# A change to a kernel

A Trainium2 kernel in Tile. Each change is traced through the code before it is run; then its result is given, and at the end why.

## The inputs

From the reference program:

~~~python
kernel_name = 'mk_adj_seq_d1_adj_256_870abe'
def setup_inputs(seed: int = 0):
    np.random.seed(seed)
    _w = jnp.asarray
    def _rec_inputs():
        import jax
        import jax.numpy as jnp
        _gk = jax.random.key(seed)
        x = -9.806e-05 + 1 * jax.random.normal(jax.random.fold_in(_gk, 1), (16, 1024, 256), jnp.float32)
        _a = jax.random.bernoulli(jax.random.fold_in(_gk, 2), 0.00390625, (1024, 1024))
        _a = jnp.logical_or(_a, jnp.swapaxes(_a, -1, -2))
        _a = jnp.logical_or(_a, jnp.eye(1024, dtype=bool))
        _af = _a.astype(jnp.float32)
        _af = _af * jax.random.uniform(jax.random.fold_in(_gk, 3), (1024, 1024), jnp.float32, 0.05, 0.189921)
        adj = _af
        return x, adj
    x, adj = _rec_inputs()
    def _L0_gnn_setup():
        import jax, jax.numpy as jnp
        import numpy as np
        B, C, D = (16, 128, 256)
        key = jax.random.key(seed)
        ks = jax.random.split(key, 12)
        s = 0.05
        return {'h_t': jax.random.normal(ks[0], (B, C, D), jnp.float32), 'A_a': jax.random.normal(ks[1], (C, C), jnp.float32) * s, 'A_m': jax.random.normal(ks[2], (C, C), jnp.float32) * s, 'W1': jax.random.normal(ks[3], (2 * D, D), jnp.float32) * s, 'b1': jax.random.normal(ks[4], (D,), jnp.float32) * s, 'W2': jax.random.normal(ks[5], (D, 1), jnp.float32) * s, 'b2': jax.random.normal(ks[6], (1,), jnp.float32) * s, 'Wa': jax.random.normal(ks[7], (D, D), jnp.float32) * s, 'ba': jax.random.normal(ks[8], (D,), jnp.float32) * s, 'Wm': jax.random.normal(ks[9], (D, D), jnp.float32) * s, 'bm': jax.random.normal(ks[10], (D,), jnp.float32) * s, 'beta1': jnp.float32(1.0), 'beta2': jnp.float32(1.0), 'beta3': jnp.float32(1.0)}
    _L0_gnn_all = _L0_gnn_setup()
    _L0_gnn_in = {k: v for k, v in _L0_gnn_all.items() if k in ('W1', 'b1', 'W2', 'b2', 'Wa', 'ba', 'Wm', 'bm', 'beta1', 'beta2', 'beta3', )}
    del _L0_gnn_all
    return {
        "x": x,
        "adj": adj,
        "L0_gnn_W1": _L0_gnn_in["W1"],
        "L0_gnn_b1": _L0_gnn_in["b1"],
        "L0_gnn_W2": _L0_gnn_in["W2"],
        "L0_gnn_b2": _L0_gnn_in["b2"],
        "L0_gnn_Wa": _L0_gnn_in["Wa"],
        "L0_gnn_ba": _L0_gnn_in["ba"],
        "L0_gnn_Wm": _L0_gnn_in["Wm"],
        "L0_gnn_bm": _L0_gnn_in["bm"],
        "L0_gnn_beta1": _L0_gnn_in["beta1"],
        "L0_gnn_beta2": _L0_gnn_in["beta2"],
        "L0_gnn_beta3": _L0_gnn_in["beta3"],
    }
~~~

## The kernel

This version passes the check below.

~~~python
from contextlib import ExitStack
import concourse.bass as bass
import concourse.tile as tile
from concourse import bass_isa, mybir
from concourse._compat import with_exitstack
FP = mybir.dt.float32
FR = mybir.dt.float32r
I32 = mybir.dt.int32
AF = mybir.ActivationFunctionType
ALU = mybir.AluOpType
AX = mybir.AxisListType
P = 128
@with_exitstack
def kernel_body(
    ctx: ExitStack,
    tc: tile.TileContext,
    x: bass.AP,
    xT: bass.AP,
    adj: bass.AP,
    adjT: bass.AP,
    W1: bass.AP,
    b1: bass.AP,
    W2: bass.AP,
    b2: bass.AP,
    Wa: bass.AP,
    ba: bass.AP,
    Wm: bass.AP,
    bm: bass.AP,
    beta1: bass.AP,
    beta2: bass.AP,
    beta3: bass.AP,
    out: bass.AP,
):
    nc = tc.nc
    B, N, D = x.shape
    NT = N // P
    DC = D // P
    GB = 4
    NG = B // GB
    GD = GB * D
    W = 64
    NW = P // W
    TW = 5
    E = TW * P
    S = 24
    U = W // 2
    V = 16
    FROM = [0, 11, 24, 37, 48]
    NEW = [0] + [v + V for v in FROM[:-1]]
    RC = 5 + S
    BIG = float(N * N)
    assert D == 256 and DC == 2 and NW == 2 and S % 8 == 0 and FROM[-1] + V == W and len(FROM) == TW
    const = ctx.enter_context(tc.tile_pool(name="const", bufs=1))
    dram = ctx.enter_context(tc.tile_pool(name="dram", bufs=1, space=bass.MemoryType.DRAM))
    table = [dram.tile([N, 2 * GD], FP, name=f"table{g}") for g in range(NG)]
    adj_flat = adjT.rearrange("v (u one) -> (v u) one", one=1)
    x_rows = x.rearrange("b n d -> n b d")
    xT_rows = xT.rearrange("b (c p) n -> p (b c) n", p=P)
    def load_rows(src, n, name, engine=nc.scalar, at_=None):
        t = const.tile([P, n], FP, name=name) if at_ is None else at_
        engine.dma_start(t, bass.AP(tensor=src.tensor, offset=src.offset, ap=[[0, P], [1, n]]))
        return t
    def load_weights(src, name, engine=nc.scalar):
        t = const.tile([P, DC, D], FP, name=name)
        engine.dma_start(t, src.rearrange("(c p) k -> p c k", p=P))
        return t
    w_u = load_weights(W1[0:D], "w_u")
    def fixed(shape, name, dt=FP):
        return const.tile(shape, dt, name=name)
    ones = fixed([P, 2], "ones")
    nc.vector.memset(ones[:, 0:1], 1.0)
    nc.vector.memset(ones[:, 1:2], -1.0)
    nc.scalar.activation(fixed([P, 2], "gated"), ones, AF.Sigmoid)
    ukey = fixed([P, N], "ukey")
    nc.vector.tensor_tensor_scan(ukey, ones[:, 0:1].to_broadcast([P, N]), ones[:, 1:2].to_broadcast([P, N]),
                                 float(N + 1), ALU.mult, ALU.add)
    upto = fixed([P, E], "upto")
    nc.vector.tensor_scalar(upto, ukey[:, :E], -1.0, float(N), ALU.mult, ALU.add)
    rows32 = fixed([P, 32], "rows32")
    nc.vector.transpose(rows32, upto[:, :32])
    row = rows32[:, 0:1]
    for q in range(1, P // 32):
        sl = slice(32 * q, 32 * q + 32)
        nc.vector.tensor_scalar(row[sl], row[sl], float(32 * q), None, ALU.add)
    late = fixed([P, 1], "late")
    nc.vector.tensor_scalar(late, row, float(W), None, ALU.is_ge)
    soon = fixed([P, 1], "soon")
    nc.vector.tensor_scalar(soon, row, float(W), None, ALU.is_lt)
    inw = fixed([P, 1], "inw")
    nc.vector.scalar_tensor_tensor(inw, late, -float(W), row, ALU.mult, ALU.add)
    bounds = fixed([P, 2, TW], "bounds")
    for j in range(TW):
        nc.gpsimd.memset(bounds[:, 0, j:j + 1], float(NEW[j]))
        nc.gpsimd.memset(bounds[:, 1, j:j + 1], float(FROM[j]))
    reached = fixed([P, TW], "reached")
    nc.vector.tensor_scalar(reached, bounds[:, 0, :], inw, None, ALU.is_le)
    start_ = fixed([P, TW], "start_")
    nc.vector.tensor_scalar(start_, upto[:, :TW], float(P), BIG, ALU.mult, ALU.add)
    nc.vector.tensor_tensor(start_, start_, reached, ALU.mult)
    nc.vector.tensor_scalar(start_, start_, -BIG, None, ALU.add)
    until = fixed([P, 1], "until")
    nc.vector.tensor_scalar(bounds[:, 1, :], bounds[:, 1, :], inw, None, ALU.is_le, ALU.add, accum_out=until)
    nc.vector.tensor_scalar(until, until, float(P), None, ALU.mult)
    place = fixed([P, TW, V], "place")
    for j in range(TW):
        nc.gpsimd.tensor_copy(place[:, j, :], upto[:, FROM[j]:FROM[j] + V])
    ident = fixed([P, P], "ident")
    nc.vector.tensor_scalar(ident, upto[:, :P], row, None, ALU.is_equal)
    slot, nth = fixed([P, E], "slot"), upto[:, :S]
    for j in range(TW):
        for half in range(2):
            nc.gpsimd.tensor_copy(
                slot[:, j * P + half * W:j * P + half * W + W].rearrange("p (e f g) -> p e f g", e=2, f=8),
                upto[:, j * P:(j + 1) * P].rearrange("p (e g half f) -> p half e f g", e=2, g=4, half=2)[:, half ^ j % 2])
    spot = fixed([P, 2], "spot")
    before = fixed([P, P], "before")
    for j in range(2):
        nc.vector.scalar_tensor_tensor(before, slot[:, j * P:(j + 1) * P], float(-j * P), ident, ALU.add, ALU.mult,
                                       accum_out=spot[:, j:j + 1])
    nc.vector.tensor_scalar(before, upto[:, :P], row, None, ALU.is_gt)
    nc.vector.tensor_scalar(before[:, W:], before[:, W:], late, None, ALU.mult)
    slot_of = fixed([P, NW, TW], "slot_of")
    for j in range(2):
        nc.vector.tensor_scalar(slot_of[:, 0, j::2], upto[:, j:TW:2], float(P), spot[:, j:j + 1], ALU.mult, ALU.add)
    nc.vector.tensor_copy(slot_of[:, 1, :], slot_of[:, 0, :])
    unit = fixed([P, P], "unit", FR)
    nc.vector.tensor_scalar(unit, upto[:, :P], 0.0, None, ALU.is_ge)
    edge = fixed([P, 1], "edge")
    nc.vector.tensor_scalar(edge, inw, 0.0, None, ALU.is_equal)
    def spread(parts, v):
        nc.vector.tensor_copy(parts, v)
        nc.vector.tensor_tensor(parts[W:], v[W:], parts[W:].bitcast(FP), ALU.subtract)
        nc.vector.tensor_scalar(parts, parts.bitcast(FP), edge, None, ALU.mult)
    b1_p = fixed([P, D], "b1_p", FR)
    bias_p = fixed([P, D], "bias_p", FR)
    uidx = const.tile([P, NT * NW, TW], I32, name="uidx")
    vidx = const.tile([P, NT * NW, TW], I32, name="vidx")
    val = const.tile([P, NT * NW, TW], FP, name="val")
    onehot = const.tile([P, NT * NW, TW, V], mybir.dt.bfloat16, name="onehot")
    whose = const.tile([P, NT * NW, E], mybir.dt.uint8, name="whose")
    thr = const.tile([P, NT], FP, name="thr")
    rest = const.tile([P, NT], FP, name="rest")
    nc.gpsimd.memset(val, 0.0)
    turns = const.tile([P, NT + 1], I32, name="turns")
    main = ctx.enter_context(ExitStack())
    gat = main.enter_context(tc.tile_pool(name="gat", bufs=1))
    one = main.enter_context(tc.tile_pool(name="one", bufs=1))
    big = main.enter_context(tc.tile_pool(name="big", bufs=2))
    hts = main.enter_context(tc.tile_pool(name="hts", bufs=1))
    wk = main.enter_context(tc.tile_pool(name="wk", bufs=3))
    lst = ExitStack()
    lists_done = lst.close
    lst = lst.enter_context(tc.tile_pool(name="lst", bufs=1))
    psc = main.enter_context(tc.tile_pool(name="psc", bufs=2, space=bass.MemoryType.PSUM))
    psa = main.enter_context(tc.tile_pool(name="psa", bufs=1, space=bass.MemoryType.PSUM))
    psm = main.enter_context(tc.tile_pool(name="psm", bufs=3, space=bass.MemoryType.PSUM))
    def small(name):
        return psm.tile([P, 512], FP, name="misc")
    def aside(vt):
        return psc.tile([P, GD], FP, name="pc") if vt < EARLY - 1 else small("pl")
    NF = 8
    at_slot, free = {}, list(range(NF))
    EARLY = 4
    fetched = []
    for i in range(NF):
        fetched.append(gat.tile([P, 2 * GD], FP, name=f"fetched{i}"))
    for unset in (fetched[NF - 3][:, :GD], fetched[NF - 2], fetched[NF - 1][:, GD:]):
        nc.gpsimd.memset(unset, 0.0)
    def lists(vt):
        key = fetched[vt + 1][:, :N] if vt < EARLY else lst.tile([P, N], FP, name="key", bufs=1)
        (nc.sync if vt < EARLY else nc.gpsimd).dma_start(key, adjT[vt * P:(vt + 1) * P, :])
        yield "load"
        R = lst.tile([P, RC], FP, name="R", bufs=4)
        top = R[:, 5:5 + S]
        count = lst.tile([P, 1], FP, name="count", bufs=4)
        unread = whose[:, vt * NW:(vt + 1) * NW, :].rearrange("p w e -> p (w e)")[:, :N]
        for c in range(0, N, N if vt < EARLY else N // 2):
            c = slice(c, c + (N if vt < EARLY else N // 2))
            nc.vector.scalar_tensor_tensor(key[:, c], key[:, c], 0.0, ukey[:, c], ALU.not_equal, ALU.mult)
            yield "op"
        yield "slot"
        nc.scalar.activation(unread, key, AF.Sign, accum_out=count)
        yield "cut"
        cand = lst.tile([P, N // P, 8], FP, name="cand", bufs=2)
        for c in range(N // P):
            nc.vector.max(cand[:, c, :], key[:, c * P:(c + 1) * P])
            if c < N // P - 1:
                yield "op"
        yield "cut"
        cut = lst.tile([P, 1], FP, name="cut", bufs=2)
        nc.vector.tensor_reduce(cut, cand[:, :, 7], AX.X, ALU.max)
        yield "op"
        keys = cand.rearrange("p c e -> p (c e)")
        nc.vector.scalar_tensor_tensor(keys, keys, cut, keys, ALU.is_ge, ALU.mult)
        yield "op"
        for s in range(0, S, 8):
            nc.vector.max(top[:, s:s + 8], keys)
            yield "op"
            if s + 8 < S:
                nc.vector.scalar_tensor_tensor(keys, keys, top[:, s + 7:s + 8], keys, ALU.is_lt, ALU.mult)
                yield "op"
        used = lst.tile([P, S], FP, name="used", bufs=4)
        nc.vector.tensor_scalar(used, top, 0.0, None, ALU.is_gt, ALU.add, accum_out=R[:, 0:1])
        yield "op"
        nc.vector.tensor_scalar(R[:, 2:3], row, float(N), float(vt * P * N), ALU.mult, ALU.add)
        yield "op"
        nc.vector.memset(R[:, 3:4], 1.0)
        yield "op"
        nc.vector.tensor_copy(R[:, 4:5], inw)
        yield "op"
        ahead_ = lst.tile([P, TW], FP, name="ahead", bufs=4)
        nc.vector.tensor_scalar(ahead_, reached, R[:, 0:1], None, ALU.mult)
        yield "step"
        pw = aside(vt)
        nc.tensor.matmul(pw[:, :TW], before, ahead_, start=True, stop=True)
        yield "wait"
        first = R[:, 1:2]
        from_ = lst.tile([P, TW], FP, name="from", bufs=4)
        nc.vector.tensor_tensor(from_, pw[:, :TW], start_, ALU.add)
        yield "op"
        nc.vector.tensor_reduce(first, from_, AX.X, ALU.max)
        yield "op"
        held = lst.tile([P, 1], FP, name="held", bufs=4)
        nc.vector.tensor_scalar(held, first, -1.0, until, ALU.mult, ALU.add)
        yield "op"
        nc.vector.tensor_scalar(held, held, 0.0, R[:, 0:1], ALU.max, ALU.min)
        yield "op"
        nc.vector.tensor_tensor(R[:, 0:1], held, first, ALU.add)
        yield "op"
        nc.vector.tensor_tensor(rest[:, vt:vt + 1], count, held, ALU.subtract)
        yield "cut"
        mark = lst.tile([P, E], FP, name="made", bufs=1)
        nc.vector.tensor_scalar(mark, slot, R[:, 0:1], None, ALU.is_lt)
        yield "op"
        none = lst.tile([P, 1], FP, name="none", bufs=4)
        nc.vector.tensor_scalar(none, held, 0.0, float(N + 1), ALU.is_equal, ALU.mult)
        yield "op"
        nc.vector.tensor_scalar(held, held, -1.0, None, ALU.add)
        yield "op"
        nc.vector.scalar_tensor_tensor(mark, slot, first, mark, ALU.is_ge, ALU.mult)
        yield "op"
        last = lst.tile([P, 1], FP, name="last", bufs=4)
        nc.vector.scalar_tensor_tensor(used, nth, held, top, ALU.is_equal, ALU.mult, accum_out=last)
        yield "op"
        nc.vector.tensor_tensor(thr[:, vt:vt + 1], last, none, ALU.add)
        yield "op"
        RR = lst.tile([P, NW, RC], FP, name="RR", bufs=2)
        few = lst.tile([P, E], mybir.dt.uint8, name="few", bufs=2)
        yield "slot"
        for w, mine in enumerate((soon, late)):
            nc.vector.tensor_scalar(RR[:, w, :], R, mine, None, ALU.mult)
        yield "step"
        nc.gpsimd.tensor_copy(few, mark)
        for w in range(NW):
            for h in range(2):
                nc.gpsimd.dma_start(whose[h * W:(h + 1) * W, vt * NW + w, :], few[w * W:(w + 1) * W])
        pe = aside(vt)
        for j in range(TW):
            nc.tensor.matmul(pe[:, j * NW * RC:(j + 1) * NW * RC], mark[:, j * P:(j + 1) * P],
                             RR.rearrange("p w r -> p (w r)"), start=True, stop=True)
        M = NW * TW
        L = lst.tile([P, M, RC], FP, name="L", bufs=2)
        nc.scalar.copy(L.rearrange("p (w j) r -> p w j r", w=NW),
                       pe[:, :M * RC].rearrange("p (j w r) -> p w j r", w=NW, r=RC))
        yield "wait"
        s_of = lst.tile([P, M], FP, name="s_of", bufs=2)
        nc.vector.tensor_tensor(s_of, slot_of.rearrange("p w j -> p (w j)"), L[:, :, 1], ALU.subtract)
        yield "op"
        eq = lst.tile([P, M, S], FP, name="eq", bufs=1)
        nc.vector.tensor_tensor(eq, nth.unsqueeze(1).to_broadcast([P, M, S]),
                                s_of.unsqueeze(2).to_broadcast([P, M, S]), ALU.is_equal)
        yield "op"
        nc.vector.tensor_tensor(eq, eq, L[:, :, 5:], ALU.mult)
        yield "op"
        k_of = lst.tile([P, M], FP, name="k_of", bufs=2)
        nc.vector.tensor_reduce(k_of, eq, AX.X, ALU.add)
        yield "op"
        sl = slice(vt * NW, (vt + 1) * NW)
        nc.vector.tensor_scalar(uidx[:, sl].rearrange("p w j -> p (w j)"), k_of, -1.0, float(N), ALU.mult, ALU.add)
        yield "op"
        nc.vector.tensor_tensor(k_of, L[:, :, 2], k_of, ALU.subtract)
        yield "op"
        nc.vector.scalar_tensor_tensor(k_of, L[:, :, 3], -BIG, k_of, ALU.mult, ALU.add)
        yield "op"
        nc.vector.tensor_scalar(vidx[:, sl].rearrange("p w j -> p (w j)"), k_of, BIG + N, None, ALU.add)
        yield "op"
        wanted.extend((i, j) for i in range(vt * NW, (vt + 1) * NW) for j in range(TW))
        yield "cut"
        col = L.rearrange("p (w j) r -> p w j r", w=NW)
        nc.vector.tensor_tensor(
            onehot[:, sl], place.unsqueeze(1).to_broadcast([P, NW, TW, V]),
            col[:, :, :, 4:5].to_broadcast([P, NW, TW, V]), ALU.is_equal)
    wanted = []
    def fetch_val(n):
        for i, j in wanted[:n]:
            nc.gpsimd.indirect_dma_start(
                out=val[:, i, j:j + 1], out_offset=None, in_=adj_flat,
                in_offset=bass.IndirectOffsetOnAxis(ap=vidx[:, i, j:j + 1], axis=0),
                bounds_check=N * N - 1, oob_is_err=False)
        del wanted[:n]
    longest = const.tile([P, NT], FP, name="longest")
    def count_rest():
        most = const.tile([P, 1], FP, name="most")
        nc.vector.tensor_reduce(most, longest, AX.X, ALU.max)
        nc.vector.tensor_copy(turns[:, :NT], longest)
        nc.vector.tensor_copy(turns[:, NT:], most)
    due = {}
    def after(step, f):
        due.setdefault(step, []).append(f)
    FIRST = 6
    order = [(g, vt) for some in (range(FIRST), range(FIRST, NT)) for g in range(2) for vt in some]
    again = [(g, vt) for g in range(2) for vt in range(FIRST, NT)]
    order += [(g, vt) for g in range(2, NG) for vt in range(NT)]
    hTs = {}
    NH = NT + 2
    def hT_places(pool, n, first=0):
        return [pool.tile([P, GB, DC, P], FP, name=f"hT{first + i}") for i in range(n)]
    hT_free = hT_places(hts, NH)
    def drop_hT(k, step=None):
        t = hTs.pop(k)
        if step is None:
            hT_free.append(t)
        else:
            after(step, lambda: hT_free.append(t))
    def load_hT(k, engine=nc.sync):
        g, nt = k
        hTs[k] = hT_free.pop(0)
        engine.dma_start(hTs[k].rearrange("p b c n -> p (b c) n"),
                         xT_rows[:, g * GB * DC:(g + 1) * GB * DC, nt * P:(nt + 1) * P])
    def load_halves(k, step):
        g, nt = k
        t = hTs[k] = hT_free.pop(0)
        for i in range(2):
            sl = slice(i * W, (i + 1) * W)
            after(step + i, lambda sl=sl: nc.gpsimd.dma_start(
                t[sl].rearrange("p b c n -> p (b c) n"),
                xT_rows[sl, g * GB * DC:(g + 1) * GB * DC, nt * P:(nt + 1) * P]))
    def copy_h(k, engine=nc.scalar):
        g, nt = k
        engine.dma_start(table[g][nt * P:(nt + 1) * P, GD:].rearrange("n (b d) -> n b d", b=GB),
                            x_rows[nt * P:(nt + 1) * P, g * GB:(g + 1) * GB, :])
    def half_product(p, hT, wt, h, begun):
        for bb in range(2):
            for i in range(DC):
                nc.tensor.matmul(p[:, bb * D:(bb + 1) * D], hT[:, 2 * h + bb, i, :], wt[:, i, :],
                                 start=(i == 0 and not begun), stop=(i == DC - 1), skip_group_check=begun)
    def add_row(p, parts):
        nc.tensor.matmul(p, unit, parts.unsqueeze(1).to_broadcast([P, 2, D]),
                         start=True, stop=False, skip_group_check=True)
    behind = []
    def copied(step, t, p):
        if step >= ROOM and step % T in BEHIND:
            behind.append((t, p))
        else:
            nc.scalar.copy(t, p)
    def rows(k, tab=None):
        g, nt = k
        for h in range(2):
            step = yield
            c = slice(2 * h * D, (2 * h + 2) * D)
            p = small("p")
            half_product(p, hTs[k], w_u, h, False)
            t = big.tile([P, 2 * D], FP, name=f"tab{h}") if tab is None else tab[:, c]
            copied(step, t, p)
            if h == 1 and k in again:
                drop_hT(k, step + 1 if tab is None else None)
            if tab is None:
                after(step + 1, lambda t=t, c=c: nc.sync.dma_start(table[g][nt * P:(nt + 1) * P, c], t))
        if tab is not None:
            after(step + 1, lambda: nc.sync.dma_start(table[g][nt * P:(nt + 1) * P, :GD], tab))
    cuts = {}
    def halves(k):
        X = cuts[k] = [big.tile([P, GD], FR, name="X", bufs=3)]
        low = one.tile([P, GD], FP, name="low")
        for h in range(2):
            step = yield
            c = slice(2 * h * D, (2 * h + 2) * D)
            p = small("p")
            add_row(p, b1_p)
            half_product(p, hTs[order[k]], w_v, h, True)
            nc.scalar.copy(X[0][:, c], p)
            nc.scalar.copy(low[:, c], p)
        after(step + (2 if k else 1), lambda: nc.vector.tensor_tensor(low, low, X[0].bitcast(FP), ALU.subtract))
        step = yield
        X.append(big.tile([P, GD], FR, name="X", bufs=3))
        copied(step, X[1][W:], X[0][W:].bitcast(FP))
        for w in range(NW):
            step = yield
            copied(step, X[w][(1 - w) * W:(2 - w) * W], low[w * W:(w + 1) * W])
    engines = mybir.EngineType
    main.enter_context(tc.manual_schedule(
        engines={engines.PE, engines.DVE, engines.Activation, engines.Pool, engines.SP}))
    def do(step):
        for f in due.pop(step, ()):
            f()
    def go(gen, step):
        try:
            gen.send(step)
        except StopIteration:
            pass
    T = TW * NW
    BS = NG * NT
    EVS = 3
    ROOM, MORE, LISTS, AHEAD = 10, 3, 110, 14
    BEHIND = (5, 6, 7, 8)
    def where(n):
        k, s = divmod(n, T)
        w, j = divmod(s, TW)
        return k, *order[k], w, j
    def fetch(n):
        k, g, vt, w, j = where(n)
        at_slot[n] = free.pop(0)
        nc.gpsimd.indirect_dma_start(
            out=fetched[at_slot[n]], out_offset=None, in_=table[g],
            in_offset=bass.IndirectOffsetOnAxis(ap=uidx[:, vt * NW + w, j:j + 1], axis=0),
            bounds_check=N - 1, oob_is_err=False)
    def whole(pieces):
        return (said for said in pieces if said not in ("op", "slot"))
    made = [whole(lists(vt)) if vt < EARLY else lists(vt) for vt in range(NT)]
    turn = [(g, vt) for g in range(2) for vt in (*range(FIRST, NT), *range(FIRST))]
    tabs = [fetched[0][:, :GD], fetched[NF - 1][:, :GD], *(f[:, GD:] for f in fetched)]
    for i in range(NT):
        load_hT(turn[i])
        if i in (0, 1, 3, 5):
            next(made[(i + 1) // 2])
    w_v = load_weights(W1[D:2 * D], "w_v", nc.sync)
    spare_ = hT_free.pop(0)
    spare = spare_.rearrange("p b c n -> p b (c n)")
    b1_b = load_rows(b1, D, "b1_b", nc.sync, spare[:, 0])
    w2_b = load_rows(W2, D, "w2_b", nc.sync)
    b2_b = load_rows(b2, 1, "b2_b", nc.sync)
    COPIES = 2
    for i in range(COPIES):
        copy_h(turn[i], nc.sync)
    script = ("r r 0 0", "r r 1 0 0", "r r 1", "r 0 0", "r r 1", "0 2 r 1", "0 0 r r", "1 2 r 1", "v r r 2", "r 1 3",
              "h 2 1 1", "h 2 2 3 u", "2 f 2 2 w h h h", "k m 3 w 3 3 3")
    marks, pcs, accs, evs, hbs, LTs, lefts = {}, {}, {}, {}, {}, {}, {}
    def load_mark(q):
        marks[q] = big.tile([P, E], FR, name="mark")
        nc.scalar.copy(marks[q], whose[:, order[q // NW][1] * NW + q % NW, :])
    def warm(times):
        acc = psa.tile([P, 2, D], FP, name="acc")
        for i in range(times):
            nc.tensor.matmul(acc, unit, b1_p.unsqueeze(1).to_broadcast([P, 2, D]), start=True, stop=True)
    m = 0
    piece = None
    parts = halves(0)
    for t, turns_ in enumerate(script):
        step = t - 100
        do(step)
        for c in turns_.split():
            if c == "r":
                if m % 2 == 0:
                    piece = rows(turn[m // 2], tabs[m // 2] if m // 2 < len(tabs) else None)
                    next(piece)
                go(piece, step)
                if m % 2 == 0 and m // 2 + COPIES < NT:
                    copy_h(turn[m // 2 + COPIES], nc.sync)
                m += 1
            elif c == "h":
                go(parts, step)
            elif c == "v":
                fetch_val(T)
                spread(b1_p, b1_b)
                next(parts)
            elif c == "f":
                for n in range(NF):
                    fetch(n)
                    if n == 2:
                        load_hT(turn[NT + 1], nc.gpsimd)
                        w_a = load_weights(Wa, "w_a", nc.gpsimd)
                        w_m = load_weights(Wm, "w_m", nc.gpsimd)
                    elif n == 5:
                        next(made[EARLY])
            elif c == "k":
                load_hT(turn[NT])
            elif c == "u":
                fetch_val(3)
            elif c == "m":
                load_mark(0)
            elif c == "w":
                warm(6)
            else:
                next(made[int(c)], None)
    do(len(script) - 100)
    def scale_late():
        nc.vector.tensor_scalar(ba_b, ba_b, be2, None, ALU.mult)
        nc.vector.scalar_tensor_tensor(bias, bias, be3, ba_b, ALU.mult, ALU.add)
        spread(bias_p, bias)
        nc.vector.tensor_scalar(ba_c, ba_c, be2, None, ALU.mult)
        nc.vector.scalar_tensor_tensor(bias_c, bias_c, be3, ba_c, ALU.mult, ALU.add)
        nc.scalar.activation(w_a, w_a, AF.Copy, scale=be2)
        nc.scalar.activation(w_m, w_m, AF.Copy, scale=be3)
        hT_free.append(spare_)
    def expand(n):
        k, g, vt, w, j = where(n)
        pcs[n] = psc.tile([P, GD], FP, name="pc")
        for h in range(2):
            c = slice(2 * h * D, (2 * h + 2) * D)
            nc.tensor.matmul(pcs[n][:, c], marks[n // TW][:, j * P:(j + 1) * P], cuts[k][w][:, c],
                             start=True, stop=True)
    def left_adj(n):
        k, g, vt, w, j = where(n)
        i = vt * NW + w
        lefts[n] = wk.tile([P, 2 * GB - 1, V], FP, name="left", bufs=5)
        nc.scalar.activation(lefts[n][:, 1::GB, :],
                             onehot[:, vt * NW + w, j, :].unsqueeze(1).to_broadcast([P, GB // 2, V]),
                             AF.Copy, scale=val[:, vt * NW + w, j:j + 1])
    running = []
    def piece_of(r, n):
        said = next(r[0], None)
        if said is None:
            running.remove(r)
        else:
            r[1:] = said not in ("slot", "step"), n + {"load": 8, "wait": 2, "slot": 1, "step": 1}.get(said, 0)
    def fill(n, gap=True):
        for r in running:
            if r[1] == gap and r[2] <= n:
                piece_of(r, n)
                break
    def add(n):
        t = fetched[at_slot[n]][:, :GD]
        nc.vector.tensor_tensor(t, t, pcs.pop(n), ALU.add)
    def gate(n):
        t = fetched[at_slot[n]][:, :GD].rearrange("p (b d) -> p b d", b=GB)
        sc = wk.tile([P, GB], FP, name="sc")
        for b in range(GB):
            fill(n)
            nc.vector.scalar_tensor_tensor(t[:, b, :], t[:, b, :], 0.0, w2_b,
                                           ALU.max, ALU.mult, accum_out=sc[:, b:b + 1])
        gt = wk.tile([P, GB], FP, name="gt")
        nc.scalar.activation(gt, sc, AF.Sigmoid, bias=b2_b)
        if n + 1 < total:
            left_adj(n + 1)
        for b in range(GB):
            nc.scalar.activation(lefts[n][:, 2 * b, :], lefts[n][:, 1 + b // 2 * GB, :],
                                 AF.Copy, scale=gt[:, b:b + 1])
    def aggregate(n):
        left, f = lefts.pop(n), fetched[at_slot[n]]
        i, r = divmod(n, 2)
        if r == 0:
            accs[i] = psa.tile([P, 2, D], FP, name="acc")
        for b in range(GB):
            nc.tensor.matmul(accs[i][b * 2 * V:(b + 1) * 2 * V, r, :],
                             left[:, 2 * b - b % 2:2 * b - b % 2 + 2].rearrange("p k v -> p (k v)"),
                             f[:, GD + b * D:GD + (b + 1) * D], start=(r == 0), stop=True, skip_group_check=True)
    def pair_end(i):
        evs[i] = one.tile([P, 2, D], FP, name=f"ev{i % EVS}")
        nc.scalar.copy(evs[i], accs.pop(i))
    def turn_over(k, w, q, step):
        if w == 0 and q == 0:
            LTs[k] = one.tile([P, GB, 2, DC, P], FP, name="LT")
        LT = LTs[k]
        apart = k == BS - 1 and w == NW - 1
        n = k * T + w * TW
        def turn(c, of, v0, v1):
            pt = small("pt").rearrange("p (k v) -> p k v", v=W)
            for j in of:
                i, r = divmod(n + j, 2)
                nc.tensor.matmul(pt[:, :, FROM[j]:FROM[j] + V], evs[i][:, r, c * P:(c + 1) * P], ident,
                                 is_transpose=True, start=(j == of[0]), stop=True, skip_group_check=True)
            copied(step, LT[:, :, :, c, w * W + v0:w * W + v1].rearrange("p b k v -> p (b k) v"), pt[:, :, v0:v1])
        if apart:
            of = [j for j, v in enumerate(FROM) if v < (q + 1) * U and v + V > q * U]
            for c in range(DC):
                turn(c, of, q * U, (q + 1) * U)
            v = slice(w * W + q * U, w * W + (q + 1) * U)
        else:
            turn(q, range(TW), 0, W)
            if not q:
                return
            v = slice(w * W, (w + 1) * W)
        def times_h():
            m = LT.rearrange("p (b two) k c n -> p b (two k c) n", two=2)[:, :, DC:3 * DC, v]
            h = hTs[order[k]].rearrange("p (b two) c n -> p b (two c) n", two=2)[:, :, :, v]
            nc.vector.tensor_tensor(m, m, h, ALU.mult)
            if apart and q == 1:
                drop_hT(order[k])
        after(step + (1 if k == BS - 1 or w else 2), times_h)
    def block_end(k):
        g, vt = order[k]
        LT, hT = LTs[k], hTs[order[k]]
        step = yield
        for e in range(DC):
            nc.scalar.activation(hT[:, :, e, :], hT[:, :, e, :], AF.Identity, scale=be1, bias=bias_c[:, e:e + 1])
        for h in range(2):
            for i, wt in ((1, w_a), (0, w_m)):
                step = yield
                if i:
                    pz = small("pz")
                else:
                    for bb in range(2):
                        for e in range(DC):
                            nc.tensor.matmul(pz[:, bb * D + e * P:bb * D + (e + 1) * P], hT[:, 2 * h + bb, e, :], ident,
                                             is_transpose=True, start=False, stop=True, skip_group_check=True)
                for bb in range(2):
                    for c in range(DC):
                        nc.tensor.matmul(pz[:, bb * D:(bb + 1) * D], LT[:, 2 * h + bb, i if bb else 1 - i, c, :], wt[:, c, :],
                                         start=(i == 1 and bb == 0 and c == 0), stop=True, skip_group_check=True)
            o = big.tile([P, 2, D], FP, name="z", bufs=4)
            copied(step, o.rearrange("p b d -> p (b d)"), pz)
            b = g * GB + 2 * h
            after(step + 1, lambda o=o, b=b: nc.sync.dma_start(
                out[b:b + 2, vt * P:(vt + 1) * P, :].rearrange("b p d -> p b d"), o))
        del LTs[k]
        drop_hT(order[k], step + 1)
    tails = [(0, W, 0), (0, W, 1), (W, U, 2), (W + U, U, 3)]
    def tail_rows(t, v, m, f):
        g, vt = order[BS - 1]
        for i in range(P // m):
            b = g * GB + i + (f * P // m if m == W else 0)
            yield hbs[BS - 1][i * m:(i + 1) * m, f, :], t[b, vt * P + v:vt * P + v + m, :]
    def tail(parts, step):
        LT, hb = LTs[BS - 1], hbs[BS - 1]
        v, m, f = parts[0]
        c = P // m
        pz = small("pz")
        n = len(parts) * D
        nc.tensor.matmul(pz[:, :n], unit, bias_p.unsqueeze(1).to_broadcast([P, len(parts), D]),
                         start=True, stop=False, skip_group_check=True)
        for i, wt in enumerate((w_m, w_a)):
            for r in range(len(parts)):
                for d in range(DC):
                    for b in range(c):
                        bb = r * c + b
                        nc.tensor.matmul(pz[b * m:(b + 1) * m, r * D:(r + 1) * D], LT[:, bb, i if bb % 2 else 1 - i, d, v:v + m],
                                         wt[:, d, :], start=False, stop=(i == 1 and d == DC - 1), skip_group_check=True)
            if i == 0:
                step = yield
        def add():
            z = hb[:, f:f + len(parts), :]
            nc.vector.scalar_tensor_tensor(z, z, be1, pz[:, :n].rearrange("p (r d) -> p r d", d=D), ALU.mult, ALU.add)
            for part in parts:
                for i, (z, o) in enumerate(tail_rows(out, *part)):
                    (nc.scalar if i % 2 else nc.sync).dma_start(o, z)
        after(step + 1, add)
    advance = {0: (3,), 2: (3,), 4: (3,)}
    start_list = dict(zip((7, 14, 44, 82), range(EARLY, NT)))
    at, pending = {}, []
    def plan(blocks, ns):
        for k, pieces in zip(blocks, ns):
            pending.append((pieces[0], k))
            at.update((n, k) for n in pieces)
    plan(turn[NT:], ((2, 4), (8, 9), (10, 15), (19, 20), (25, 29), (30, 35), (39, 40), (45, 47)))
    for g, first in ((2, 60), (3, 140)):
        plan([(g, vt) for vt in range(NT)], ((first + 9 + 10 * i, first + 14 + 10 * i) for i in range(NT)))
    pending.extend((order.index(k) * T - T + 1, k) for k in again)
    pending.sort()
    begun = set(turn[:NT])
    end = ending = parts = piece = last = None
    def made_rows(n):
        nonlocal piece, last
        while pending and (pending[0][1] in hTs or hT_free and pending[0][0] - AHEAD <= n):
            k = pending.pop(0)[1]
            if k not in hTs:
                load_hT(k, nc.sync)
            if k not in begun:
                copy_h(k, nc.sync)
                begun.add(k)
        if n in at:
            if at[n] != last:
                last = at[n]
                piece = rows(last)
                next(piece)
            go(piece, n)
    def products(n, k, s):
        nonlocal end, ending, parts
        made_rows(n)
        if n < ROOM and s in (7, 8):
            turn_over(k, 0, s - 7, n)
        if k + 1 < BS and s in ((0, 2, 5, 6, 7) if n >= ROOM else (0, 2, 3, 5, 6)):
            if s == 0:
                parts = halves(k + 1)
                next(parts)
            go(parts, n)
        if s == 8 and n >= ROOM and k < BS:
            for q in range(2):
                turn_over(k, 0, q, n)
        if s in (4, 5, 6, 7) and 0 < k < BS:
            if s == 4:
                ending = block_end(k - 1)
                next(ending)
                go(ending, n)
            go(ending, n)
        if s == 2 and 0 < k < BS:
            for q in range(2):
                turn_over(k - 1, 1, q, n)
        if n == total - 1:
            turn_over(k, 1, 0, n)
            end = tail(tails[:2], n)
            next(end)
        elif n == total:
            go(end, n)
            turn_over(k - 1, 1, 1, n)
        if n >= total:
            end = tail([tails[2 + n - total]], n)
            next(end)
            go(end, n)
            go(end, n)
    for n in range(2):
        expand(n)
    left_adj(0)
    total = BS * T
    ahead = NF
    add(0)
    def refill():
        nonlocal ahead
        while free and ahead < total:
            fetch(ahead)
            ahead += 1
    def gather_in(n):
        aggregate(n)
        free.append(at_slot.pop(n))
        refill()
        fetch_val(1 + (n % 3 == 0))
        if n % 2:
            ends.append(n // 2)
    def pair_ends():
        while ends:
            pair_end(ends.pop(0))
    done, ends = 0, []
    def gather_to(last_in):
        nonlocal done
        while done < min(last_in, total):
            gather_in(done)
            done += 1
    for n in range(total + 2):
        k, s = divmod(n, T)
        if n < ROOM or n > total - 4:
            gather_to(n - (n < ROOM))
        pair_ends()
        if n % TW == (n < ROOM) and n // TW + 1 < total // TW:
            load_mark(n // TW + 1)
        if n + 2 < total:
            expand(n + 2)
        if n >= ROOM:
            fill(n, False)
        if n < total - 3:
            products(n, k, s)
        if n >= ROOM and n % 2 == 0:
            gather_to(n)
        if n + 1 < total:
            add(n + 1)
        if n < total:
            gate(n)
        while behind:
            nc.scalar.copy(*behind.pop(0))
        do(n)
        if n >= total - 3:
            products(n, k, s)
        if n == 1:
            bias = load_rows(bm, D, "bias", nc.sync, spare[:, 1])
            ba_b = load_rows(ba, D, "ba_b", nc.sync, spare[:, 2])
            bias_c, ba_c = fixed([P, DC], "bias_c"), fixed([P, DC], "ba_c")
            nc.sync.dma_start(bias_c, bm.rearrange("(c p) -> p c", p=P))
            nc.sync.dma_start(ba_c, ba.rearrange("(c p) -> p c", p=P))
            be1 = load_rows(beta1, 1, "be1", nc.sync)
            be2 = load_rows(beta2, 1, "be2", nc.sync)
            be3 = load_rows(beta3, 1, "be3", nc.sync)
            after(10, scale_late)
        if n == total - 6:
            hbs[BS - 1] = hT_free.pop(0).rearrange("p b c n -> p b (c n)")
            for v, m, f in tails:
                for h, o in tail_rows(x, v, m, f):
                    nc.sync.dma_start(h, o)
        for i in advance.get(n, ()):
            next(made[i], None)
        if n in start_list:
            running.append([made[start_list[n]], True, n])
            piece_of(running[-1], n)
        if n < ROOM:
            fill(n, False)
        if n == LISTS:
            assert not running and all(next(x, None) is None for x in made)
            lists_done()
            more = main.enter_context(tc.tile_pool(name="more", bufs=1))
            hT_free.extend(hT_places(more, MORE, NH))
        if n == 120:
            nc.gpsimd.partition_all_reduce(longest, rest, P, bass_isa.ReduceOp.max)
            after(n + 12, count_rest)
    do(total + 2)
    assert not due and not hTs and all(next(x, None) is None for x in made)
    main.close()
    any_left = nc.values_load(turns[0:1, NT:NT + 1], min_val=0, max_val=N,
                              skip_runtime_bounds_check_because="a count of at most N")
    with tc.If(any_left > 0):
        with ExitStack() as s2:
            fb = s2.enter_context(tc.tile_pool(name="fb", bufs=1))
            fw = s2.enter_context(tc.tile_pool(name="fw", bufs=2))
            b1_f = load_rows(b1, D, "fb_b1", nc.sync, fb.tile([P, D], FP, name="fb_b1"))
            fps = s2.enter_context(tc.tile_pool(name="fps", bufs=1, space=bass.MemoryType.PSUM))
            for vt in range(NT):
                hb = fb.tile([P, B, D], FP, name="fb_h")
                nc.sync.dma_start(hb, x_rows[vt * P:(vt + 1) * P, :, :])
                pvb = fb.tile([P, B, D], FP, name="fb_pv")
                for b in range(B):
                    hT = fw.tile([P, DC, P], FP, name="fb_hT")
                    nc.sync.dma_start(hT, xT_rows[:, b * DC:(b + 1) * DC, vt * P:(vt + 1) * P])
                    pp = fps.tile([P, D], FP, name="fb_pp")
                    for c in range(DC):
                        nc.tensor.matmul(pp, hT[:, c, :], w_v[:, c, :], start=(c == 0), stop=(c == DC - 1))
                    nc.vector.tensor_tensor(pvb[:, b, :], pp, b1_f, ALU.add)
                adj_b = fb.tile([P, N], FP, name="fb_adj")
                nc.sync.dma_start(adj_b, adjT[vt * P:(vt + 1) * P, :])
                key = fb.tile([P, N], FP, name="fb_key")
                nc.vector.scalar_tensor_tensor(key, adj_b, 0.0, ukey, ALU.not_equal, ALU.mult)
                nc.vector.scalar_tensor_tensor(key, key, thr[:, vt:vt + 1], key, ALU.is_lt, ALU.mult)
                am = fb.tile([P, 2, B, D], FP, name="fb_am")
                nc.vector.memset(am, 0.0)
                f = fb.tile([P, 2 * GD], FP, name="fb_f")
                nc.vector.memset(f, 0.0)
                n_turns = nc.values_load(turns[0:1, vt:vt + 1], min_val=0, max_val=N,
                                         skip_runtime_bounds_check_because="a count of at most N")
                with tc.For_i(0, n_turns, 1):
                    top = fw.tile([P, 8], FP, name="fb_top")
                    nc.vector.max(top, key)
                    idx = fw.tile([P, 1], I32, name="fb_idx")
                    nc.vector.tensor_scalar(idx, top[:, 0:1], -1.0, float(N), ALU.mult, ALU.add)
                    v1 = fw.tile([P, 1], FP, name="fb_val")
                    pick = fw.tile([P, N], FP, name="fb_pick", bufs=1)
                    nc.vector.scalar_tensor_tensor(pick, ukey, top[:, 0:1], adj_b, ALU.is_equal, ALU.mult,
                                                   accum_out=v1)
                    nc.vector.scalar_tensor_tensor(key, key, top[:, 0:1], key, ALU.is_lt, ALU.mult)
                    for g in range(NG):
                        nc.gpsimd.indirect_dma_start(
                            out=f, out_offset=None, in_=table[g],
                            in_offset=bass.IndirectOffsetOnAxis(ap=idx, axis=0),
                            bounds_check=N - 1, oob_is_err=False)
                        sc = fw.tile([P, GB], FP, name="fb_sc")
                        for b in range(GB):
                            hid = fw.tile([P, D], FP, name="fb_hid")
                            nc.vector.tensor_tensor(hid, f[:, b * D:(b + 1) * D], pvb[:, g * GB + b, :], ALU.add)
                            nc.vector.scalar_tensor_tensor(hid, hid, 0.0, w2_b, ALU.max, ALU.mult,
                                                           accum_out=sc[:, b:b + 1])
                        wt = fw.tile([P, GB], FP, name="fb_wt")
                        nc.scalar.activation(wt, sc, AF.Sigmoid, bias=b2_b)
                        nc.vector.tensor_scalar(wt, wt, v1, None, ALU.mult)
                        for b in range(GB):
                            hu = f[:, GD + b * D:GD + (b + 1) * D]
                            gb = g * GB + b
                            nc.vector.scalar_tensor_tensor(am[:, 0, gb, :], hu, v1, am[:, 0, gb, :],
                                                           ALU.mult, ALU.add)
                            nc.vector.scalar_tensor_tensor(am[:, 1, gb, :], hu, wt[:, b:b + 1], am[:, 1, gb, :],
                                                           ALU.mult, ALU.add)
                nc.vector.tensor_tensor(am[:, 0], am[:, 0], hb, ALU.mult)
                ob = out[:, vt * P:(vt + 1) * P, :].rearrange("b p d -> p b d")
                nc.sync.dma_start(hb, ob)
                for b in range(B):
                    pt = fps.tile([P, 2, DC, P], FP, name="fb_pt")
                    lt = fw.tile([P, 2, DC, P], FP, name="fb_lt")
                    for k in range(2):
                        for c in range(DC):
                            nc.tensor.transpose(pt[:, k, c, :], am[:, k, b, c * P:(c + 1) * P], ident)
                    nc.vector.tensor_copy(lt, pt)
                    pz = fps.tile([P, D], FP, name="fb_pz")
                    for k, w in enumerate((w_m, w_a)):
                        for c in range(DC):
                            nc.tensor.matmul(pz, lt[:, k, c, :], w[:, c, :],
                                             start=(k == 0 and c == 0), stop=(k == 1 and c == DC - 1))
                    nc.vector.tensor_tensor(hb[:, b, :], pz, hb[:, b, :], ALU.add)
                nc.sync.dma_start(ob, hb)
_W = ["W1", "b1", "W2", "b2", "Wa", "ba", "Wm", "bm", "beta1", "beta2", "beta3"]
_OUTS = [((16, 1024, 256), "float32")]
def kernel(**inputs):
    import numpy as _np
    import concourse.bacc as _bacc
    import concourse.tile as _tile
    from concourse import mybir as _mybir
    from concourse.bass_utils import run_bass_kernel_spmd as _run
    nc = _bacc.Bacc("TRN2", target_bir_lowering=False, num_devices=1)
    x, adj = _np.asarray(inputs["x"]), _np.asarray(inputs["adj"])
    laid = {"x": x, "xT": x.transpose(0, 2, 1), "adj": adj, "adjT": adj.T}
    for name in _W:
        a = _np.asarray(inputs["L0_gnn_" + name])
        laid[name] = a if name in ("W1", "Wa", "Wm") else a.reshape(-1)
    arrays, args = {}, []
    for name, a in laid.items():
        a = _np.ascontiguousarray(a)
        arrays[f"in_{name}_dram"] = a
        args.append(nc.dram_tensor(f"in_{name}_dram", a.shape, _mybir.dt.from_np(a.dtype), kind="ExternalInput").ap())
    for i, (shape, dtype) in enumerate(_OUTS):
        dt = _mybir.dt.from_np(_np.dtype(dtype))
        args.append(nc.dram_tensor(f"out_{i}_dram", shape, dt, kind="ExternalOutput").ap())
    with _tile.TileContext(nc) as tc:
        kernel_body(tc, *args)
    r = _run(nc, [arrays], core_ids=[0])
    return r.results[0]["out_0_dram"]
~~~

## The check

Each version is built for the chip and then run in the instruction-level simulator with its race detector on. The run must end, and the outputs must be finite and agree with the reference within bounds. A version can fail by a data race, a semaphore race, a deadlock, NaN or inf, wrong values, a read of memory that it has not written, or a refusal by the build. The simulator fills memory that was never written with NaN and refuses most reads of bytes that still belong to an earlier tile. Tile gives a tile its slot at its first write; tiles of one tag take their slots in the order in which the code first writes them, while other ready work may be reordered; a deadlock over slots is found when the kernel is built.

## Change 1, to the kernel above

~~~diff
--- before.py
+++ after.py
@@ -184,7 +184,7 @@
         cand = lst.tile([P, N // P, 8], FP, name="cand", bufs=2)
         for c in range(N // P):
             nc.vector.max(cand[:, c, :], key[:, c * P:(c + 1) * P])
-            if c < N // P - 1:
+            if c % 2 and c < N // P - 1:
                 yield "op"
         yield "cut"
         cut = lst.tile([P, 1], FP, name="cut", bufs=2)
@@ -201,11 +201,8 @@
                 yield "op"
         used = lst.tile([P, S], FP, name="used", bufs=4)
         nc.vector.tensor_scalar(used, top, 0.0, None, ALU.is_gt, ALU.add, accum_out=R[:, 0:1])
-        yield "op"
         nc.vector.tensor_scalar(R[:, 2:3], row, float(N), float(vt * P * N), ALU.mult, ALU.add)
-        yield "op"
         nc.vector.memset(R[:, 3:4], 1.0)
-        yield "op"
         nc.vector.tensor_copy(R[:, 4:5], inw)
         yield "op"
         ahead_ = lst.tile([P, TW], FP, name="ahead", bufs=4)
@@ -231,10 +228,8 @@
         yield "cut"
         mark = lst.tile([P, E], FP, name="made", bufs=1)
         nc.vector.tensor_scalar(mark, slot, R[:, 0:1], None, ALU.is_lt)
-        yield "op"
         none = lst.tile([P, 1], FP, name="none", bufs=4)
         nc.vector.tensor_scalar(none, held, 0.0, float(N + 1), ALU.is_equal, ALU.mult)
-        yield "op"
         nc.vector.tensor_scalar(held, held, -1.0, None, ALU.add)
         yield "op"
         nc.vector.scalar_tensor_tensor(mark, slot, first, mark, ALU.is_ge, ALU.mult)
@@ -277,7 +272,6 @@
         yield "op"
         sl = slice(vt * NW, (vt + 1) * NW)
         nc.vector.tensor_scalar(uidx[:, sl].rearrange("p w j -> p (w j)"), k_of, -1.0, float(N), ALU.mult, ALU.add)
-        yield "op"
         nc.vector.tensor_tensor(k_of, L[:, :, 2], k_of, ALU.subtract)
         yield "op"
         nc.vector.scalar_tensor_tensor(k_of, L[:, :, 3], -BIG, k_of, ALU.mult, ALU.add)
@@ -307,10 +301,9 @@
     due = {}
     def after(step, f):
         due.setdefault(step, []).append(f)
-    FIRST = 6
-    order = [(g, vt) for some in (range(FIRST), range(FIRST, NT)) for g in range(2) for vt in some]
-    again = [(g, vt) for g in range(2) for vt in range(FIRST, NT)]
-    order += [(g, vt) for g in range(2, NG) for vt in range(NT)]
+    TWICE = 2
+    order = [(g, vt) for g in range(NG) for vt in range(NT)]
+    again = [(1, vt) for vt in range(NT - TWICE, NT)]
     hTs = {}
     NH = NT + 2
     def hT_places(pool, n, first=0):
@@ -401,7 +394,7 @@
     T = TW * NW
     BS = NG * NT
     EVS = 3
-    ROOM, MORE, LISTS, AHEAD = 10, 3, 110, 14
+    ROOM, MORE, LISTS, AHEAD = 10, 3, 70, 14
     BEHIND = (5, 6, 7, 8)
     def where(n):
         k, s = divmod(n, T)
@@ -417,7 +410,7 @@
     def whole(pieces):
         return (said for said in pieces if said not in ("op", "slot"))
     made = [whole(lists(vt)) if vt < EARLY else lists(vt) for vt in range(NT)]
-    turn = [(g, vt) for g in range(2) for vt in (*range(FIRST, NT), *range(FIRST))]
+    turn = [(g, vt) for g in range(2) for vt in (*range(NT - TWICE, NT), *range(NT - TWICE))]
     tabs = [fetched[0][:, :GD], fetched[NF - 1][:, :GD], *(f[:, GD:] for f in fetched)]
     for i in range(NT):
         load_hT(turn[i])
@@ -467,7 +460,6 @@
                 for n in range(NF):
                     fetch(n)
                     if n == 2:
-                        load_hT(turn[NT + 1], nc.gpsimd)
                         w_a = load_weights(Wa, "w_a", nc.gpsimd)
                         w_m = load_weights(Wm, "w_m", nc.gpsimd)
                     elif n == 5:
@@ -512,7 +504,7 @@
         if said is None:
             running.remove(r)
         else:
-            r[1:] = said not in ("slot", "step"), n + {"load": 8, "wait": 2, "slot": 1, "step": 1}.get(said, 0)
+            r[1:] = said not in ("slot", "step"), n + {"load": 5, "wait": 2, "slot": 1, "step": 1}.get(said, 0)
     def fill(n, gap=True):
         for r in running:
             if r[1] == gap and r[2] <= n:
@@ -635,18 +627,17 @@
                     (nc.scalar if i % 2 else nc.sync).dma_start(o, z)
         after(step + 1, add)
     advance = {0: (3,), 2: (3,), 4: (3,)}
-    start_list = dict(zip((7, 14, 44, 82), range(EARLY, NT)))
+    start_list = dict(zip((4, 10, 27, 40), range(EARLY, NT)))
     at, pending = {}, []
     def plan(blocks, ns):
         for k, pieces in zip(blocks, ns):
             pending.append((pieces[0], k))
             at.update((n, k) for n in pieces)
-    plan(turn[NT:], ((2, 4), (8, 9), (10, 15), (19, 20), (25, 29), (30, 35), (39, 40), (45, 47)))
+    plan(turn[NT:], ((2, 4), (11, 14), (19, 24), (25, 28), (29, 34), (39, 44), (49, 54), (59, 64)))
     for g, first in ((2, 60), (3, 140)):
         plan([(g, vt) for vt in range(NT)], ((first + 9 + 10 * i, first + 14 + 10 * i) for i in range(NT)))
     pending.extend((order.index(k) * T - T + 1, k) for k in again)
     pending.sort()
-    begun = set(turn[:NT])
     end = ending = parts = piece = last = None
     def made_rows(n):
         nonlocal piece, last
@@ -654,12 +645,10 @@
             k = pending.pop(0)[1]
             if k not in hTs:
                 load_hT(k, nc.sync)
-            if k not in begun:
-                copy_h(k, nc.sync)
-                begun.add(k)
         if n in at:
             if at[n] != last:
                 last = at[n]
+                copy_h(last, nc.sync)
                 piece = rows(last)
                 next(piece)
             go(piece, n)
~~~

### Trace

1. The hunks in order.
- In `lists`: `cand` yields at c = 1, 3, 5 only, and five `yield "op"` lines go. Instruction order inside a list is unchanged; tags `key`, `cand`, `R`, `made` and PSUM `misc` move in time.
- `order` becomes plain group by group, and `again` shrinks to (1,6), (1,7).
- `LISTS` goes 110 to 70: pool `lst` closes and `more` opens earlier.
- `turn` uses `TWICE`, with the same value as before.
- The script's `load_hT(turn[NT+1])` goes.
- The "load" delay goes 8 to 5.
- `start_list` becomes 4, 10, 27, 40.
- The group 1 plan moves to (2,4), (11,14), (19,24), (25,28), (29,34), (39,44), (49,54), (59,64).
- `begun` goes, and `copy_h` moves to a block's first row piece.

2. Names. `FIRST` was used in `order`, `again` and `turn`; all three are rewritten. `begun` loses both its definition and its uses. No undefined name remains.

3. hT places before the loop. NH = 10. Eight go to `turn[0..7]` (group 0) and one to `spare_`. None is dropped now, since `k in again` is false for group 0. The "k" letter pops the tenth for (1,6). The removed load would have popped an empty list, so its removal fits.

4. hT places in the loop. (1,6) has rows at n = 2, 4; `drop_hT(k, step + 1)` frees its place in do(5). At n=6 (1,7) takes it (11-14 ≤ 6), and its rows are at 11, 14, freed in do(15). `scale_late` returns `spare_` in do(10), so (1,0) loads at 11 and (1,1) at 16, before 19 and 25. `block_end(k-1)` finishes at n = 10k+7 and frees in do(10k+8): 18, 28, 38, 48, 58, 68. So (1,2) loads at 19, (1,3) at 29, (1,4) at 39, (1,5) at 49, (2,0) at 59, (2,1) at 69, against first rows at 29, 39, 49, 59, 69, 79. All are present.

5. Later places. At n=70 three places are added. Live then: blocks 6 and 7, (1,0) to (1,5), (2,0), (2,1), so ten of thirteen. One load and one drop per ten steps follow; (2,2) at 75 leaves two free, and do(78) restores three. The reloads (1,6) at 117 and (1,7) at 127 bring the free count to 1 and then 0. Drops at 128, 138, 148 feed the loads at 135, 145, 155. `halves` reads (1,6) first at n=130, after 117. No missing key appears.

6. Table contents. Group 0 copies are all issued before the loop, two ahead of the script and six in it (`m // 2 + COPIES < NT`). Groups 1 to 3 get `copy_h` once, on the first piece; the two reloads are not in `at` a second time, so there is no double copy. The last group 1 rows are at n=64, written out in do(65). `fetch(80)` is issued in `gather_in(72)`. Group 2 ends at 145 against fetch 160 at n=152, and group 3 at 225 against 232. Every read follows its writes in program order, so Tile sees the dependency.

7. Are the lists ready under the new order? `gate` gives four gap pieces a step.
- vt 4: key at 4 and 5, Sign at 6, cand at 7, `pw` at 11, read in gate(13), `pe` at 17, `uidx` at 20, onehot at 21. Needed by fetch(40) at 32.
- vt 5: load at 10, Sign at 18, `pw` at 24, read at 26, `pe` at 30, `uidx` at 33. Needed at 42.
- vt 6: load at 27, key at 34, Sign and cand at 35, `pw` at 39, `pe` at 45, `uidx` at 48. Needed at 52.
- vt 7: load at 40, key at 45, Sign at 46, `pw` at 52, read at 54, RR at 57, `pe` at 58, `uidx` first in gate(61). Needed by fetch(70), issued in `gather_in(62)` at n=62, after gate(61).
The margin for vt 7 is one step, but it holds.

8. Values for vt 7. `wanted` is extended in the fourth fill of gate(61). The backlog is empty: vt 6's ten entries went in from 48, and gathers 49 to 60 take sixteen. Gathers 61 to 68 take 1,1,2,1,1,2,1,1 = 10, all issued by n=68. `left_adj(70)` is in gate(69). The zero from `memset(val, 0.0)` is thus never used in place of a value. For vt 1 to 3, 27 entries remain after the script, and gathers 0 to 20 take 28, as before the change.

9. `whose` and `onehot`. `load_mark(14)` at n=65 follows vt 7's DMAs at 58; q = 12 at 55 follows 45; q = 10 at 45 follows 30; q = 8 at 35 follows 17. vt 7's onehot at 62 precedes 69.

10. Single-buffered tags. The vt 5 key load at 10 follows vt 4's last cand read at 7; 27 follows 18; 40 follows 35. `made`: vt 4 is read by `pe` at 17 and vt 5 writes at 27; 30 then 42; 45 then 55. The last stage of vt 3 is n=4, before vt 4's mark at 14. No write is placed ahead of the release that it needs.

11. PSUM `misc`, three slots, is the sharpest question: does the new piece at n=28 hold a fourth? 28 % 10 is 8, in `BEHIND`, so the rows tile waits for the end of the step, as do both `pt` tiles of `turn_over(k, 0, q, n)`. That is three. vt 5's `pw` was read at 26 and its `pe` comes at 30, so nothing else is live; `pz` from 26 was flushed at 27. Three fit.

12. Other crowded steps. n=25: `pw` (24 to 26), `pz` held from 24, rows tile: three. n=24: `pw`, a rows tile copied at once, `pz`. n=58: `pe`, copied at once, then two `pt`. n=45: `pe` and `pz`. n=12 and 52: `pw` with tiles copied at once. None needs a fourth slot before a release already in program order.

13. Closing `lst` at 70. vt 7's generator ends at n=62, so `running` is empty. vt 0 to 3 use `whole`, which already dropped "op", so the removed yields change none of their step counts; vt 3 has ten stages and seven plus three calls. The assertion holds, and `more` then takes space that the lists have left, with three hT tiles as before. `rest` is complete before the reduction at n=120.

14. In-place change of hT. `block_end` scales hT; group 0 rows are done in the script, (1,5) at 64 against its block end near 144, and (1,6), (1,7) are reloaded. No row product reads a scaled tile.

15. Weighing. No fault follows from the printed lines. The riskiest accesses are fetch(70), whose `uidx` is written in gate(61) one step ahead, and the rows tile at n=28, closed by vt 5's `pw` read at 26. Both are tight and look fitted to the new schedule. The forecast is that the version passes, with residual risk in a miscounted slot.

Verdict before the run: it passes the check (chance of passing: 86 in 100).

### Result

The version passed the check. It also gave the right result on a Trainium2 chip.

## Why change 1 passed

A near version read memory that it had not written, or went out of bounds:

~~~text
RuntimeError: Attempt to read data for sbuf tensor uidx_141 (id: 29) accessed memory that's uninitialized
~~~

From that version to this one:

~~~diff
--- before.py
+++ after.py
@@ -185,5 +185,5 @@
         for c in range(N // P):
             nc.vector.max(cand[:, c, :], key[:, c * P:(c + 1) * P])
-            if c < N // P - 1:
+            if c % 2 and c < N // P - 1:
                 yield "op"
         yield "cut"
@@ -202,9 +202,6 @@
         used = lst.tile([P, S], FP, name="used", bufs=4)
         nc.vector.tensor_scalar(used, top, 0.0, None, ALU.is_gt, ALU.add, accum_out=R[:, 0:1])
-        yield "op"
         nc.vector.tensor_scalar(R[:, 2:3], row, float(N), float(vt * P * N), ALU.mult, ALU.add)
-        yield "op"
         nc.vector.memset(R[:, 3:4], 1.0)
-        yield "op"
         nc.vector.tensor_copy(R[:, 4:5], inw)
         yield "op"
@@ -232,8 +229,6 @@
         mark = lst.tile([P, E], FP, name="made", bufs=1)
         nc.vector.tensor_scalar(mark, slot, R[:, 0:1], None, ALU.is_lt)
-        yield "op"
         none = lst.tile([P, 1], FP, name="none", bufs=4)
         nc.vector.tensor_scalar(none, held, 0.0, float(N + 1), ALU.is_equal, ALU.mult)
-        yield "op"
         nc.vector.tensor_scalar(held, held, -1.0, None, ALU.add)
         yield "op"
@@ -278,5 +273,4 @@
         sl = slice(vt * NW, (vt + 1) * NW)
         nc.vector.tensor_scalar(uidx[:, sl].rearrange("p w j -> p (w j)"), k_of, -1.0, float(N), ALU.mult, ALU.add)
-        yield "op"
         nc.vector.tensor_tensor(k_of, L[:, :, 2], k_of, ALU.subtract)
         yield "op"
@@ -634,5 +628,5 @@
         after(step + 1, add)
     advance = {0: (3,), 2: (3,), 4: (3,)}
-    start_list = dict(zip((7, 12, 23, 34), range(EARLY, NT)))
+    start_list = dict(zip((4, 10, 27, 40), range(EARLY, NT)))
     at, pending = {}, []
     def plan(blocks, ns):
~~~

The tightest place is the first `fetch` of a late list. Here `gather_to(n)` is called at even n and runs while `done` is below `n`, so `gather_in(62)`, whose `refill` issues `fetch(70)`, comes at n=64. That fetch takes `uidx[:, vt * NW + w, j:j + 1]` for vt 7.

Here vt 7 loads at 40, shares the four `fill(n)` calls of each `gate` with vt 6, issues `pw` at 52 and `pe` at 58, and writes `uidx` in gate(61).

The near version has `start_list` (7, 12, 23, 34) and more pieces: 20 instead of 13 between Sign and `pw`, and 13 instead of 11 between `pw` and `RR`. Since `fill` serves the first runnable list in `running`, vt 7 starts earlier yet finishes later: `pw` at 55, `pe` at 62, `uidx` in gate(65), after `fetch(70)`. By the same count its vt 4, 5 and 6 write `uidx` in gates 25, 41 and 53, ahead of fetches at 34, 44 and 54.

So the message's read of `uidx_141` is likely vt 7's; it does not name the fetch. The rule, from code and message: a gather issued before its index write has no earlier writer to wait for, and reads unwritten bytes. Merging pieces and the new starts put every write first.

The trace in hindsight. The forecast was right, and step 7 decided it: its gate numbers for all four lists recount exactly.

Step 1, "five `yield "op"` lines go": six go.
Step 3, "The removed load would have popped an empty list": letter "f" comes before "k" in the script, so that load would have taken the tenth place, and the load of "k" would have popped the empty list.
Step 6, "fetch 160 at n=152" and "232": 154 and 234.
Step 7, needs "at 32", "42", "52" and `gather_in(62)` "at n=62": 34, 44, 54 and 64. "The margin for vt 7 is one step": the fetch comes three steps after gate(61).
Step 8, "Gathers 61 to 68" "all issued by n=68": gather 68 is at n=70; gathers 60 to 66 take the ten, by n=68. Its "gathers 49 to 60" are likewise 48 to 59, since gather 60 comes at n=62, after gate(61); they too take sixteen.
Step 15, "one step ahead": three.

The result settles the slot doubts of steps 11 and 12.

To carry over. When background list work is cut into different pieces or given new start steps, replay the shared fills list by list, and compare the step of each index write with the step at which the gather using it is issued, taking that step from the loop's exact bound.
